# A change to a kernel

A Trainium2 kernel in raw Bass. Each change is traced through the code before it is run; then its result is given, and at the end why.

## The inputs

From the reference program:

~~~python
kernel_name = 'mk_recurrent_d1_jaxref_r8_9c4b99'
~~~

The reference program's inputs, by name, type and shape:

~~~text
L0_attn_u: float32 [2, 1024, 512]
L0_attn_Lambda_ri: float32 [64, 2]
L0_attn_p_ri: float32 [64, 2]
L0_attn_q_ri: float32 [64, 2]
L0_attn_Vc_ri: float32 [64, 64, 2]
L0_attn_Ct_ri: float32 [1, 64, 2]
L0_attn_Bp: float32 [64, 1]
L0_attn_D: float32 [1]
L0_attn_log_step: float32 [1]
L0_ffn_w1: float32 [1376, 512]
L0_ffn_w3: float32 [1376, 512]
L0_ffn_w2: float32 [512, 1376]
L0_ffn_lora_A1: float32 [16, 512]
L0_ffn_lora_B1: float32 [1376, 16]
L0_ffn_lora_A3: float32 [16, 512]
L0_ffn_lora_B3: float32 [1376, 16]
L0_ffn_lora_A2: float32 [16, 1376]
L0_ffn_lora_B2: float32 [512, 16]
~~~

## The kernel

This version passes the check below. Parts that the changes do not touch are left out, as marked.

~~~python
from contextlib import ExitStack
import numpy as np
import concourse.bass as bass
from concourse import mybir
ALU = mybir.AluOpType
ACT = mybir.ActivationFunctionType
F32 = mybir.dt.float32
F32R = mybir.dt.float32r
P = 128
D = 512
HID = 1376
R = 16
LORA_SCALE = 2.0
ROWS = 2048
NS = 64
BLK = 512
NBLK = ROWS // BLK
RT = BLK // P
DC = D // P
HT = (HID + P - 1) // P
EPS = 1e-5
COS, MASK, SIGN, MINUS_HALF, EULER, MINUS_ONE, EPSILON, EYE = 0, 4, 6, 7, 9, 10, 14, 16
MINUS_LOG_STEP, TWO_OVER_STEP, MINUS_RE, MINUS_IM = 0, 1, 2, 3
def hs(j):
    return min(P, HID - j * P)
PAIRED_FROM = 3
def group(t):
    if t < PAIRED_FROM:
        return t, hs(t)
    t0 = t - (t - PAIRED_FROM) % 2
    return t0, hs(t0) + hs(t0 + 1)
def group_end(t):
    return t if t < PAIRED_FROM else group(t)[0] + 1
def part_chunks(t):
    if t < PAIRED_FROM:
        return range(DC)
    h = t - group(t)[0]
    return range(h * DC // 2, (h + 1) * DC // 2)
def part_cols(t):
    return len(part_chunks(t)) * group(t)[1]
LINE = 256
def tile_units(t0):
    return -(-group(t0)[1] * 4 // LINE) * LINE // 4
def w13_starts():
    at, top = {}, 0
    for t0 in sorted({group(t)[0] for t in range(HT)}):
        for kind in (1, 3):
            at[kind, t0] = top
            top += 2 * DC * tile_units(t0) * 4
    return at, top
W13_AT, W13_BYTES = w13_starts()
PART_AT = [sum(part_cols(u) for u in range(t)) for t in range(HT)]
ST_COLS = 2 * D + HID
MV_COLS = 2 * HID + D
LORA_COLS = ST_COLS + MV_COLS
A_COL = {1: 0, 3: D, 2: 2 * D}
B_COL = {1: ST_COLS, 3: ST_COLS + HID, 2: ST_COLS + 2 * HID}
FIRST_COLS = {1: 2 * D, 3: 2 * D + 2 * P, 2: 2 * D + 5 * P}
LORA_FIRST = 3 * D + 5 * P
LANES_ST, LANES_MV = ST_COLS * R // P, MV_COLS * R // P
STACK = ((1, 0), (0, 1), (0, 0))
STACK_STEP = P // R
PLAIN = {1: 1, 3: 1, 2: 0}
A_FIRST = {1: 0, 3: D, 2: 2 * D + 4 * P}
FOLD_FIRST = [(1, 0), (3, 0), (1, 1), (3, 1), (2, 0)]
def folds(place, j):
    if j == 0 or j == HT - 1:
        return []
    if j == 1:
        return {"gate": [(1, 2)], "up": [(3, 2), (1, 3)], "down": [(2, 1), (3, 3)]}[place]
    if place == "down":
        return [(2, j)] if j < HT - 2 else [(2, HT - 2), (2, HT - 1)]
    return [(1 if place == "gate" else 3, j + 2)] if j < HT - 2 else []
FOLDS = FOLD_FIRST + [f for j in range(HT) for p in ("gate", "up", "down") for f in folds(p, j)]
FOLD_NO = {f: n for n, f in enumerate(FOLDS)}
POOL_LO = [(3, 1), (1, 3), (3, 3), (3, 4)]
DVE_LO = [f for f in FOLDS if f not in POOL_LO]
NORM_AT_FIRST = {(HT - 1, "up"): (0,), (HT - 1, "down"): (1,), "out": (2, 3)}
SPLIT_AT_FIRST = {(HT - 1, "down"): (0,), "out": (1, 2, 3)}
NORM_AT = {(5, "down"): (0,), (6, "down"): (1,), (7, "down"): (2,), (8, "down"): (3,), "out": ()}
SPLIT_AT = {(6, "down"): (0,), (7, "down"): (1,), (8, "down"): (2,), (9, "down"): (3,), "out": ()}
MOMENTS_AT_FIRST = {(4, "down"): (0,), (5, "down"): (1,), (6, "down"): (2, 3)}
MOMENTS_AT = {(r, "down"): (r,) for r in range(RT)}
RECIPROCAL_AT = [(2, "down"), (3, "down")]
KAPPA_AT, KROW_AT = (5, "gate"), (6, "down")
TOEPLITZ_AT = (8, "up")
# ... lines 87 to 96 left out
def spare_table():
    table, count = {}, [0, 0]
    for n, use in enumerate(spare_uses()):
        table[use] = (n % 2, count[n % 2])
        count[n % 2] += 1
    for c in (0, 1):
        table["conv", 0, c] = (c, count[c])
    return table
SPARE = spare_table()
def spare(b, use, first):
    if first:
        return SPARE[use]
    bank, n = SPARE["conv", 0, use[2]]
    return bank, n + b
def s4_constants():
    L = D
# ... lines 113 to 115 left out
    half = np.pi * l / L
# ... lines 117 to 121 left out
    powers = np.tile([-0.5, -0.5, np.e, -1.0, -1.0, -1.0, -1.0, EPS, EPS], (P, 1))
# ... lines 123 to 129 left out
def build(nc, x, xT, w1, w3, w2, lora, lora_st, lora_mv, s4_lanes, s4_vc, s4_bp, s4_scalars, trig, lanes, dft, outT):
    ctx = ExitStack()
    with ctx:
        base = (nc.sbuf_base + 63) // 64 * 64
        def at(name, shape, off, dt=F32):
            return nc.alloc_sbuf_tensor_at(name, shape, dt, offset=base + off)
        top = [0]
        def put(name, shape, dt=F32, line=32):
            off = (top[0] + line - 1) // line * line
            top[0] = off + int(np.prod(shape[1:])) * 4
            return at(name, shape, off, dt)
# ... lines 141 to 149 left out
        xn_off = top[0]
        xn = put("xn", [P, RT, D])
        g = put("g", [P, BLK])
        tz = put("tz", [P, D])
        lane_c = put("lane_c", [P, EYE + P])
        lane_d = put("lane_d", [P, 8])
        stats = put("stats", [P, 2, 6])
        moments = put("moments", [P, 4, 2])
        scales = put("scales", [P, 2, RT])
        bp_sb = put("bp_sb", [NS, 1])
        scal = put("scal", [P, 2])
        small = put("small", [P, 4])
        bvec = put("bvec", [P, 2])
        vmat = put("vmat", [P, 8])
        vtmp = put("vtmp", [P, 16])
        kap = put("kap", [P, 4, 8])
        cplx = put("cplx", [P, 12, 4])
        coef = put("coef", [P, 4])
        assert base + top[0] <= nc.sbuf_usable_end
        xnt = at("normal_rows", [P, 2, 2, DC, BLK], xt_off)
        raw = at("raw", [P, 6, BLK], xt_off + 2 * DC * BLK * 4)
        lr = at("lora_first", [R, LORA_FIRST], W13_AT[1, 7])
        spread = at("lora_spread", [P, LANES_ST + LANES_MV], W13_AT[3, 3])
        spread_hl = at("lora_spread_split", [P, 2, LANES_ST + LANES_MV], W13_AT[1, 5], F32R)
        s4_tile = 5
        top[0] = w2f_off + s4_tile * 2 * D * 4
        trig_sb = put("trig_sb", [P, 2, D])
        den_re = put("den_re", [P, D])
# ... lines 178 to 193 left out
        k_dram = nc.dram_tensor("k_scratch", [P, P + D], F32, kind="Internal")
        scales_dram = nc.dram_tensor("scales_scratch", [2, BLK], F32, kind="Internal")
        def bank(name):
            return ctx.enter_context(nc.psum_tensor(name, [P, BLK], F32))
        h1, h3 = bank("h1"), bank("h3")
# ... lines 199 to 201 left out
        OUT_ORDER = (3, 2, 1, 0)
        def sem(name):
            return ctx.enter_context(nc.semaphore(name))
        x_in = [sem(f"x_in{i}") for i in range(RT)]
        rows_in = [sem(f"rows_in{i}") for i in range(2)]
        raw_in = [sem(f"raw_in{i}") for i in range(6)]
        lora_in, const_in = sem("lora_in"), sem("const_in")
        spread_in, stack_in, stack_cleared = sem("spread_in"), sem("stack_in"), sem("stack_cleared")
        s4_in, bvec_in, dft_in = sem("s4_in"), sem("bvec_in"), sem("dft_in")
        res0_in, res_in = sem("res0_in"), sem("res_in")
        scale_rows_in, tz_in = sem("scale_rows_in"), sem("tz_in")
        out_done, scales_stored, k_stored = sem("out_done"), sem("scales_stored"), sem("k_stored")
        stats_done, stats_seen, moments_ready = sem("stats_done"), sem("stats_seen"), sem("moments_ready")
        eps_added, rstd_ready, shift_step, shift_ready = map(sem, ("eps_added", "rstd_ready", "shift_step", "shift_ready"))
        xn_ready, xt_turned = sem("xn_ready"), sem("xt_turned")
        scaled, normed = sem("scaled"), sem("normed")
        xhi_done, xlo_done = sem("xhi_done"), sem("xlo_done")
        fold_ready, fold_added, whi_done = sem("fold_ready"), sem("fold_added"), sem("whi_done")
        wlo_done, wlo_pool = sem("wlo_done"), sem("wlo_pool")
        spread_hi, spread_lo = sem("spread_hi"), sem("spread_lo")
        spare_free = [sem("spare_free0"), sem("spare_free1")]
        h1_ready, h3_ready, silu_done, g_done = map(sem, ("h1_ready", "h3_ready", "silu_done", "g_done"))
        ghi_done, glo_done, g_used = map(sem, ("ghi_done", "glo_done", "g_used"))
        g_cleared, table_loaded = sem("g_cleared"), sem("table_loaded")
        conv_ready, f_ready, gate_done, conv_used, res_done = map(
            sem, ("conv_ready", "f_ready", "gate_done", "conv_used", "res_done"))
        small_ready, den_ready, mag_ready, inv_ready, res_ready = map(
            sem, ("small_ready", "den_ready", "mag_ready", "inv_ready", "res_ready"))
# ... lines 230 to 235 left out
        def w13_tile(kind, j, hl):
            t0 = group(j)[0]
            n = DC * tile_units(t0)
            s = W13_AT[kind, t0] // 4 + hl * n
            u = (j - t0) * P
            return w13[:, s:s + n].rearrange("p (c u) -> p c u", c=DC)[:, :, u:u + P]
        def folded(kind, j, hl):
            if kind == 2:
                return w2f[0:hs(j), j, hl, :]
            t0, units = group(j)
            n = DC * tile_units(t0)
            s = W13_AT[kind, t0] // 4 + hl * n
            chunks = part_chunks(j)
            return w13[:, s:s + n].rearrange("p (c u) -> p c u", c=DC)[:, chunks[0]:chunks[-1] + 1, 0:units]
        def raw_slot(kind, j):
            return (kind - 1) * 2 + j % 2
        def raw_tile(kind, j):
            s = raw_slot(kind, j)
            if kind == 2:
                return raw[0:hs(j), s, :]
            return raw[:, s, 0:part_cols(j)].rearrange("p (c u) -> p c u", u=group(j)[1])
        def fold_cols(kind, j):
            return D if kind == 2 else part_cols(j)
        def wait_split(eng, kind, j):
            if (kind, j) in POOL_LO:
                eng.wait_ge(wlo_pool, POOL_LO.index((kind, j)) + 1)
            else:
                eng.wait_ge(wlo_done, DVE_LO.index((kind, j)) + 1)
        def resid(par, c):
            return xres[:, bass.ds(par * half_res + c * BLK, BLK)]
        def row_tile(b, r):
            if isinstance(b, int) and b < 2:
                return (xn, rows_1)[b][:, r, :]
            return rows_next[:, r % 2, :]
        def wait_residual(eng, b):
            if isinstance(b, int) and b == 0:
                eng.wait_ge(res0_in, 16)
            else:
                eng.wait_ge(res_in, 16 * b)
        def wait_group(eng, kind, j):
            for t in range(group(j)[0], group_end(j) + 1):
                wait_split(eng, kind, t)
        block = ctx.enter_context(nc.Block())
        @block.sync
        def _(sync):
            def load_rows(b, pair):
                src = x[bass.ds(b * BLK, BLK), :].rearrange("(p r) d -> p r d", r=RT)[:, 2 * pair:2 * pair + 2, :]
                if isinstance(b, int) and b < 2:
                    dst = rows_1[:, 2 * pair:2 * pair + 2, :]
                else:
                    sync.wait_ge(stats_done, b * RT + 2 * pair)
                    dst = rows_next[:, :, :]
                sync.dma_start(dst, src).then_inc(rows_in[pair], 16)
            def spread_scales(b):
                sync.wait_ge(shift_ready, (b + 1) * (RT // 2))
                sync.dma_start(scales_dram[:, :].rearrange("k (p r) -> p k r", r=RT), scales[:, :, :]) \
                    .then_inc(scales_stored, 16)
                sync.wait_ge(scales_stored, 16 * b)
                row = bass.AP(tensor=scales_dram, offset=0, ap=[[0, P], [BLK, 2], [1, BLK]])
                sync.dma_start(scale_rows[:, :, :], row).then_inc(scale_rows_in, 16)
            def load_raw(kind, j):
                if j >= 2:
                    wait_split(sync, kind, j - 2)
                if kind == 2:
                    src = w2[j * P:j * P + hs(j), :]
                else:
                    src = (w1 if kind == 1 else w3)[:, PART_AT[j]:PART_AT[j] + part_cols(j)]
                s = raw_slot(kind, j)
                dst = raw[0:hs(j), s, :] if kind == 2 else raw[:, s, 0:part_cols(j)]
                sync.dma_start(dst, src).then_inc(raw_in[s], 16)
            def load_residual(b, par):
                dst = xres[:, bass.ds(par * half_res, DC * BLK)].rearrange("p (c r) -> p c r", c=DC)
                src = xT[:, :, bass.ds(b * BLK, BLK)]
                sync.dma_start(dst, src).then_inc(res0_in if isinstance(b, int) and b == 0 else res_in, 16)
            def store(b, par):
                for n, c in enumerate(OUT_ORDER):
                    sync.wait_ge(res_done, b * DC + n + 1)
                    sync.dma_start(outT[c * P:(c + 1) * P, bass.ds(b * BLK, BLK)], resid(par, c)).then_inc(out_done, 16)
            def load_tile(r):
                sync.dma_start(xn[:, r, :], x[r * P:(r + 1) * P, :]).then_inc(x_in[r], 16)
            load_tile(0)
            sync.dma_start(lr[:, :], lora).then_inc(lora_in, 16)
            load_tile(1)
            sync.dma_start(lane_c[:, :], lanes).then_inc(const_in, 16)
            load_raw(1, 0)
            load_tile(2)
            load_tile(3)
            load_raw(3, 0)
            sync.dma_start(spread[:, 0:LANES_ST], lora_st).then_inc(spread_in, 16)
            sync.dma_start(spread[:, LANES_ST:LANES_ST + LANES_MV], lora_mv).then_inc(spread_in, 16)
            for kind, j in FOLD_FIRST[2:]:
                load_raw(kind, j)
            sync.dma_start(lane_d[:, :], s4_lanes).then_inc(s4_in, 16)
            sync.dma_start(scal[:, :], s4_scalars.to_broadcast([P, 2])).then_inc(s4_in, 16)
# ... lines 330 to 334 left out
            sync.wait_ge(spread_lo, 1)
            sync.wait_ge(stack_cleared, 2)
            for n, (st, mv) in enumerate(STACK):
                for hl, cols, lane_cols in ((st, slice(0, ST_COLS), slice(0, LANES_ST)),
                                            (mv, slice(ST_COLS, LORA_COLS), slice(LANES_ST, LANES_ST + LANES_MV))):
                    sync.dma_start(lst[n:P:STACK_STEP, cols].bitcast(F32).rearrange("r (k c) -> r k c", k=P // R),
                                   spread_hl[:, hl, lane_cols].bitcast(F32)).then_inc(stack_in, 16)
            early = [(1, 2), (3, 2), (1, 3), (3, 3)]
            for kind, j in early:
# ... lines 344 to 349 left out
            load_rows(1, 1)
            sync.wait_ge(xt_turned, RT)
            load_residual(1, 1)
            for kind, j in later[6:]:
# ... lines 354 to 368 left out
        def _(act):
            def fold_hi(kind, j):
                act.wait_ge(fold_added, FOLD_NO[kind, j] + 1)
                if (kind, j) == (1, rows_tile):
                    act.wait_ge(stats_done, 2 * RT)
                nc.scalar.copy(folded(kind, j, 0), raw_tile(kind, j)).then_inc(whi_done, 1)
            def rows_hi(r):
                act.wait_ge(xt_turned, r + 1)
                nc.scalar.copy(xt[:, 0, 0, :, r * P:(r + 1) * P],
                               f[r][:, :].rearrange("p (c u) -> p c u", c=DC)).then_inc(xhi_done, 1)
            def next_hi(b, c, par):
                act.wait_ge(normed, (b - 1) * DC + c + 1)
                nc.scalar.copy(xt[:, par, 0, c, :], xnt[:, par, 1, c, :]).then_inc(xhi_done, 1)
            def hidden(b, j):
                t = b * HT + j
                act.wait_ge(h1_ready, t + 1)
                if not (isinstance(b, int) and t == 0):
                    act.wait_ge(glo_done, t)
                nc.scalar.activation(g[:, :], h1[:, :], ACT.Silu).then_inc(silu_done, 1)
            def hidden_hi(b, j):
                t = b * HT + j
                act.wait_ge(g_done, t + 1)
                if j > 0:
                    act.wait_ge(g_used, b * (HT - 1) + j)
                elif not isinstance(b, int) or b > 0:
                    act.wait_ge(f_ready, b * DC)
                nc.scalar.copy(ghl[:, 0, :], g[:, :]).then_inc(ghi_done, 1)
            def rows_norm(r):
                act.wait_ge(shift_ready, r // 2 + 1)
                nc.scalar.activation(xn[:, r, :], xn[:, r, :], ACT.Identity, bias=scales[:, 1, r:r + 1],
                                     scale=scales[:, 0, r:r + 1]).then_inc(xn_ready, 1)
            def out_gate(b):
                for n, c in enumerate(OUT_ORDER):
                    e = b * DC + n
                    act.wait_ge(f_ready, e + 1)
                    if n >= 2 or not isinstance(b, int) or b > 0:
                        act.wait_ge(res_done, e - 1)
                    nc.scalar.activation(gate[:, n % 2, :], f[c][:, :], ACT.Silu).then_inc(gate_done, 1)
            def body(b, par_next, first, last):
                norm_at = NORM_AT_FIRST if first else NORM_AT
                for j in range(HT):
                    for place in ("gate", "up", "down"):
                        if place == "gate" and not (first and j == 0):
                            hidden(b, j)
                        if first:
                            for kind, t in folds(place, j):
                                fold_hi(kind, t)
                        if place == "up":
                            hidden_hi(b, j)
                        for c in () if last else norm_at.get((j, place), ()):
                            next_hi(b + 1, c, par_next)
                        if first and (j, place) == (1, "gate"):
                            act.wait_ge(s4_in, 16 * 3)
                            act.wait_ge(small_ready, 1)
                            for out, trig_row, n in ((den_re, 1, MINUS_RE), (den_im, 1, MINUS_IM), (res, 0, TWO_OVER_STEP)):
                                nc.scalar.activation(out[:, :], trig_sb[:, trig_row, :], ACT.Identity,
                                                     scale=small[:, n:n + 1]).then_inc(den_ready, 1)
                        if first and (j, place) == KAPPA_AT:
                            act.wait_ge(kappa_ready, 1)
                            nc.scalar.copy(kap[:, :, :], sp[SPARE[("kappa",)][0]][:, 0:32].rearrange("p (c k) -> p c k", c=4)) \
                                .then_inc(kappa_copied, 1)
                            act.wait_ge(kappa_copied, 1)
                            act.sem_inc(spare_free[SPARE[("kappa",)][0]], 1)
                        if first and (j, place) == KROW_AT:
                            act.wait_ge(krow_ready, 1)
                            nc.scalar.copy(even_odd[:, :, :],
                                           sp[SPARE[("krow",)][0]][:, :].rearrange("p (a t) -> p a t", a=2)) \
                                .then_inc(krow_copied, 1)
                            act.wait_ge(krow_copied, 1)
                            act.sem_inc(spare_free[SPARE[("krow",)][0]], 1)
                        if first and (j, place) == TOEPLITZ_AT:
                            act.wait_ge(tz_in, 16)
                            nc.scalar.copy(tzs[:, 0, :], tz[:, :]).then_inc(tz_hi, 1)
                for c in () if last else norm_at["out"]:
                    next_hi(b + 1, c, par_next)
                out_gate(b)
            act.wait_ge(g_cleared, 1)
            nc.scalar.activation(g[:, P:P + 1], g[:, 0:1], ACT.Silu).then_inc(table_loaded, 1)
            nc.scalar.copy(lst[:, ST_COLS:LORA_COLS], g[:, 0:1].to_broadcast([P, MV_COLS])).then_inc(stack_cleared, 1)
            rows_norm(0)
            rows_norm(1)
            fold_hi(1, 0)
            rows_hi(0)
            rows_hi(1)
            rows_norm(2)
            rows_norm(3)
            fold_hi(3, 0)
            rows_hi(2)
            rows_hi(3)
            act.wait_ge(spread_in, 32)
            nc.scalar.copy(spread_hl[:, 0, :], spread[:, :]).then_inc(spread_hi, 1)
            fold_hi(1, 1)
            hidden(0, 0)
            fold_hi(3, 1)
            fold_hi(2, 0)
            act.wait_ge(b_ready, 1)
            nc.scalar.copy(bvec[:, :], sp[SPARE[("B",)][0]][:, 0:2]).then_inc(b_copied, 1)
            act.wait_ge(b_copied, 1)
            act.sem_inc(spare_free[SPARE[("B",)][0]], 1)
            body(0, 1, True, False)
            with act.Fori(1, NBLK - 1) as b:
                body(b, (b + 1) % 2, False, False)
            body(NBLK - 1, None, False, True)
        @block.vector
        def _(dve):
            def fold_add(kind, j):
                n = FOLD_NO[kind, j]
                bk = SPARE["fold", (kind, j)][0]
                dve.wait_ge(raw_in[raw_slot(kind, j)], 16 * (j // 2 + 1))
                dve.wait_ge(fold_ready, n + 1)
                rt = raw_tile(kind, j)
                low = sp[bk][0:rt.shape[0], 0:fold_cols(kind, j)]
                if kind != 2:
                    low = low.rearrange("p (c u) -> p c u", u=group(j)[1])
                nc.vector.scalar_tensor_tensor(out=rt, in0=low,
                                               scalar=LORA_SCALE, in1=rt, op0=ALU.mult, op1=ALU.add) \
                    .then_inc(fold_added, 1)
                dve.wait_ge(fold_added, n + 1)
                dve.sem_inc(spare_free[bk], 1)
            def fold_lo(kind, j):
                if (kind, j) in POOL_LO:
                    return
                dve.wait_ge(whi_done, FOLD_NO[kind, j] + 1)
                nc.vector.tensor_tensor(folded(kind, j, 1), raw_tile(kind, j), folded(kind, j, 0).bitcast(F32),
                                        ALU.subtract).then_inc(wlo_done, 1)
            def rows_moments(b, r):
                i = b * RT + r
                if isinstance(b, int) and b == 0:
                    dve.wait_ge(x_in[r], 16)
                else:
                    dve.wait_ge(rows_in[r // 2], 16 * b)
                nc.vector.bn_stats(stats[:, r % 2, :], row_tile(b, r)).then_inc(stats_done, 1)
                dve.wait_ge(stats_done, i + 1)
                dve.sem_inc(stats_seen, 1)
                nc.vector.bn_aggr(moments[:, r, :], stats[:, r % 2, :]).then_inc(moments_ready, 1)
            def rows_lo(r):
                dve.wait_ge(xhi_done, r + 1)
                nc.vector.tensor_tensor(xt[:, 0, 1, :, r * P:(r + 1) * P],
                                        f[r][:, :].rearrange("p (c u) -> p c u", c=DC),
                                        xt[:, 0, 0, :, r * P:(r + 1) * P].bitcast(F32),
                                        ALU.subtract).then_inc(xlo_done, 1)
            def next_shift(b, c, par):
                dve.wait_ge(scaled, (b - 1) * DC + c + 1)
                part = xnt[:, par, 1, c, :]
                nc.vector.tensor_tensor(part, part, scale_rows[:, 1, :], ALU.add).then_inc(normed, 1)
            def next_lo(b, c, par):
                dve.wait_ge(xhi_done, b * DC + c + 1)
                nc.vector.tensor_tensor(xt[:, par, 1, c, :], xnt[:, par, 1, c, :],
                                        xt[:, par, 0, c, :].bitcast(F32), ALU.subtract).then_inc(xlo_done, 1)
            def hidden_mul(b, j):
                t = b * HT + j
                dve.wait_ge(silu_done, t + 1)
                dve.wait_ge(h3_ready, t + 1)
                nc.vector.tensor_tensor(g[:, :], g[:, :], h3[:, :], ALU.mult).then_inc(g_done, 1)
            def hidden_lo(b, j):
                t = b * HT + j
                dve.wait_ge(ghi_done, t + 1)
                nc.vector.tensor_tensor(ghl[:, 1, :], g[:, :], ghl[:, 0, :].bitcast(F32),
                                        ALU.subtract).then_inc(glo_done, 1)
            def out_sum(b, par):
                for n, c in enumerate(OUT_ORDER):
                    e = b * DC + n
                    dve.wait_ge(gate_done, e + 1)
                    dve.wait_ge(conv_ready, e + 1)
                    nc.vector.tensor_tensor(gate[:, n % 2, :], gate[:, n % 2, :], conv[c][:, :], ALU.mult) \
                        .then_inc(conv_used, 1)
                    dve.wait_ge(conv_used, e + 1)
                    if c < 2:
                        dve.sem_inc(spare_free[c], 1)
                    wait_residual(dve, b)
                    nc.vector.tensor_tensor(resid(par, c), resid(par, c), gate[:, n % 2, :], ALU.add) \
                        .then_inc(res_done, 1)
            def body(b, par, par_next, first, last):
                norm_at = NORM_AT_FIRST if first else NORM_AT
                split_at = SPLIT_AT_FIRST if first else SPLIT_AT
                moments_at = MOMENTS_AT_FIRST if first else MOMENTS_AT
                late = []
                for j in range(HT):
                    for place in ("gate", "up", "down"):
                        if place == "up" and not (first and j == 0):
                            hidden_mul(b, j)
                        if first:
                            now = folds(place, j)
                            for f_ in late:
                                fold_lo(*f_)
                            for f_ in now:
                                fold_add(*f_)
                            for f_ in now[:-1]:
                                fold_lo(*f_)
                            late = now[-1:]
                        if place == "up":
                            hidden_lo(b, j)
                        if first and (j, place) in RECIPROCAL_AT:
                            n = RECIPROCAL_AT.index((j, place))
                            dve.wait_ge(mag_ready, 1)
                            part = mag[:, n * D // len(RECIPROCAL_AT):(n + 1) * D // len(RECIPROCAL_AT)]
                            nc.vector.reciprocal(part, part).then_inc(inv_ready, 1)
                        for c in () if last else norm_at.get((j, place), ()):
                            next_shift(b + 1, c, par_next)
                        for c in () if last else split_at.get((j, place), ()):
                            next_lo(b + 1, c, par_next)
                        for r in () if last else moments_at.get((j, place), ()):
                            rows_moments(b + 1, r)
                if not last:
                    for c in norm_at["out"]:
                        next_shift(b + 1, c, par_next)
                    for c in split_at["out"]:
                        next_lo(b + 1, c, par_next)
                out_sum(b, par)
            nc.vector.memset(g[:, 0:P], 0.0).then_inc(g_cleared, 1)
            rows_moments(0, 0)
            rows_moments(0, 1)
            rows_moments(0, 2)
            fold_add(1, 0)
            rows_moments(0, 3)
            fold_lo(1, 0)
            rows_lo(0)
            rows_lo(1)
            fold_add(3, 0)
            fold_lo(3, 0)
            rows_lo(2)
            rows_lo(3)
            fold_add(1, 1)
            fold_lo(1, 1)
            fold_add(3, 1)
            fold_lo(3, 1)
            hidden_mul(0, 0)
            fold_add(2, 0)
            fold_lo(2, 0)
            body(0, 0, 1, True, False)
            with dve.Fori(1, NBLK - 1) as b:
                body(b, b % 2, (b + 1) % 2, False, False)
            body(NBLK - 1, (NBLK - 1) % 2, None, False, True)
        @block.tensor
        def _(pe):
            def take(b, use, first):
                bk, n = spare(b, use, first)
                if not isinstance(n, int) or n > 0:
                    pe.wait_ge(spare_free[bk], n)
                return sp[bk]
            def fold(kind, j):
                bankt = take(0, ("fold", (kind, j)), True)
                plain = j <= PLAIN[kind]
                a, bc = (A_FIRST[kind], FIRST_COLS[kind]) if plain else (A_COL[kind], B_COL[kind])
                fac = lr if plain else lst
                if (kind, j) == (1, PLAIN[1] + 1):
                    pe.wait_ge(stack_in, 2 * len(STACK) * 16)
                if kind == 2:
                    mm = pe.matmul(bankt[0:hs(j), :], fac[:, a + j * P:a + j * P + hs(j)], fac[:, bc:bc + D],
                                   start=True, stop=True)
                else:
                    t0, units = group(j)
                    for n, c in enumerate(part_chunks(j)):
                        mm = pe.matmul(bankt[:, n * units:(n + 1) * units], fac[:, a + c * P:a + (c + 1) * P],
                                       fac[:, bc + t0 * P:bc + t0 * P + units], start=True, stop=True)
                mm.then_inc(fold_ready, 1)
            def turn_rows(r):
                pe.wait_ge(xn_ready, r + 1)
                for c in range(DC):
                    mm = pe.transpose(f[r][:, c * P:(c + 1) * P], xn[:, r, c * P:(c + 1) * P], lane_c[:, EYE:EYE + P])
                mm.then_inc(xt_turned, 1)
            def three(out, w, m, start, stop):
                pe.matmul(out, w[1], m[0], start=start, stop=False)
                pe.matmul(out, w[0], m[1], start=False, stop=False)
                return pe.matmul(out, w[0], m[0], start=False, stop=stop)
            def hidden(b, par, j, kind, out, rows=slice(0, BLK)):
                for c in range(DC):
                    if j == 0 and kind == 1 and not (isinstance(b, int) and b == 0):
                        pe.wait_ge(xlo_done, b * DC + c + 1)
                    mm = three(out[:, rows], [w13_tile(kind, j, hl)[:, c, :] for hl in (0, 1)],
                               [xt[:, par, hl, c, rows] for hl in (0, 1)], c == 0, c == DC - 1)
                return mm
            def keep_busy(n):
                for _ in range(n):
                    pe.matmul(h1[:, 0:P], g[:, 0:P], g[:, 0:P], start=True, stop=True)
            def start():
                lo, hi = slice(0, BLK // 2), slice(BLK // 2, BLK)
                pe.wait_ge(g_cleared, 1)
                keep_busy(7)
                pe.wait_ge(lora_in, 16)
                fold(1, 0)
                fold(3, 0)
                keep_busy(1)
                pe.wait_ge(const_in, 16)
                turn_rows(0)
                turn_rows(1)
                keep_busy(2)
                pe.wait_ge(whi_done, 1)
                pe.wait_ge(xhi_done, RT // 2)
                for c in range(DC):
                    pe.matmul(h1[:, lo], w13_tile(1, 0, 0)[:, c, :], xt[:, 0, 0, c, lo], start=(c == 0), stop=False)
                wait_split(pe, 1, 0)
                pe.wait_ge(xlo_done, RT // 2)
                for c in range(DC):
                    pe.matmul(h1[:, lo], w13_tile(1, 0, 1)[:, c, :], xt[:, 0, 0, c, lo], start=False, stop=False)
                    pe.matmul(h1[:, lo], w13_tile(1, 0, 0)[:, c, :], xt[:, 0, 1, c, lo], start=False, stop=(c == DC - 1))
                turn_rows(2)
                turn_rows(3)
                wait_split(pe, 3, 0)
                hidden(0, 0, 0, 3, h3, lo)
                fold(1, 1)
                pe.wait_ge(xlo_done, RT)
                hidden(0, 0, 0, 1, h1, hi).then_inc(h1_ready, 1)
                fold(3, 1)
                hidden(0, 0, 0, 3, h3, hi).then_inc(h3_ready, 1)
                fold(2, 0)
                bankt = take(0, ("B",), True)
                pe.wait_ge(bvec_in, 32)
                for ri in range(2):
                    mm = pe.matmul(bankt[:, ri:ri + 1], vc_sb[:, ri * P:(ri + 1) * P], bp_sb[:, :], start=True, stop=True)
                mm.then_inc(b_ready, 1)
            def down_wait(b, j):
                t = b * HT + j
                pe.wait_ge(ghi_done, t + 1)
                pe.wait_ge(glo_done, t + 1)
                if j == 0 and (not isinstance(b, int) or b > 0):
                    pe.wait_ge(gate_done, b * DC)
            def down_chunk(j, c):
                return three(f[c][:, :], [w2f[:, j, hl, c * P:(c + 1) * P] for hl in (0, 1)],
                             [ghl[:, hl, :] for hl in (0, 1)], j == 0, j == HT - 1)
            def down(b, j):
                down_wait(b, j)
                for c in range(DC):
                    mm = down_chunk(j, c)
                mm.then_inc(g_used, 1)
# ... lines 694 to 725 left out
            def body(b, par, first):
                if first:
                    start()
                for j in range(1 if first else 0, HT):
                    t = b * HT + j
                    if first:
                        wait_group(pe, 1, j)
                    if j > 0:
                        pe.wait_ge(silu_done, t)
                    else:
                        pe.wait_ge(conv_used, (b - 1) * DC + 1)
                    if first and j == HT - 1:
                        pe.wait_ge(pads_cleared, 3)
                    hidden(b, par, j, 1, h1).then_inc(h1_ready, 1)
                    if first:
                        extras(j, "gate")
                    if first:
                        wait_group(pe, 3, j)
                    if j > 0:
                        pe.wait_ge(g_done, t)
                    else:
                        pe.wait_ge(conv_used, (b - 1) * DC + 2)
                    hidden(b, par, j, 3, h3).then_inc(h3_ready, 1)
                    if first:
                        extras(j, "up")
                    if j > 0:
                        if first:
                            wait_split(pe, 2, j - 1)
                        down(b, j - 1)
                    if first:
                        extras(j, "down")
                if first:
                    pe.wait_ge(tz_lo, 1)
                    wait_split(pe, 2, HT - 1)
                for n, c in enumerate(OUT_ORDER):
                    if n < DC - 1:
                        convolve(b, par, c, first)
                    if n == 0:
                        down_wait(b, HT - 1)
                    down_chunk(HT - 1, c).then_inc(f_ready, 1)
                    if n == DC - 1:
                        convolve(b, par, c, first)
# ... lines 768 to 771 left out
        def _(pool):
            steps = [0]
            def then(ins):
                steps[0] += 1
                ins.then_inc(s4_step, 1)
                pool.wait_ge(s4_step, steps[0])
            def ts(out, a, scalar, op):
                return nc.gpsimd.tensor_scalar(out, a, scalar, None, op)
            def tt(out, a, c, op):
                return nc.gpsimd.tensor_tensor(out, a, c, op)
            def rows_rstd(b, r):
                two, n = slice(r, r + 2), b * (RT // 2) + r // 2 + 1
                pool.wait_ge(moments_ready, b * RT + r + 2)
                tt(scales[:, 0, two], moments[:, two, 1], lane_c[:, EPSILON:EPSILON + 2], ALU.add).then_inc(eps_added, 1)
                pool.wait_ge(eps_added, n)
                tt(scales[:, 0, two], scales[:, 0, two], lane_c[:, MINUS_HALF:MINUS_HALF + 2], ALU.pow) \
                    .then_inc(rstd_ready, 1)
                pool.wait_ge(rstd_ready, n)
                tt(scales[:, 1, two], moments[:, two, 0], scales[:, 0, two], ALU.mult).then_inc(shift_step, 1)
                pool.wait_ge(shift_step, n)
                tt(scales[:, 1, two], scales[:, 1, two], lane_c[:, MINUS_ONE:MINUS_ONE + 2], ALU.mult) \
                    .then_inc(shift_ready, 1)
            def next_scale(b, par):
                pool.wait_ge(scale_rows_in, 16 * b)
                pool.wait_ge(res_in, 16 * b)
                for c in range(DC):
                    tt(xnt[:, par, 1, c, :], resid(par, c), scale_rows[:, 0, :], ALU.mult).then_inc(scaled, 1)
            nc.gpsimd.memset(lst[:, 0:ST_COLS].bitcast(F32), 0.0).then_inc(stack_cleared, 1)
            pool.wait_ge(const_in, 16)
            for r in range(0, RT, 2):
                rows_rstd(0, r)
            def fold_lo(kind, j):
                pool.wait_ge(whi_done, FOLD_NO[kind, j] + 1)
                tt(folded(kind, j, 1), raw_tile(kind, j), folded(kind, j, 0).bitcast(F32), ALU.subtract) \
                    .then_inc(wlo_pool, 1)
                pool.wait_ge(wlo_pool, POOL_LO.index((kind, j)) + 1)
            pool.wait_ge(spread_hi, 1)
            tt(spread_hl[:, 1, :], spread[:, :], spread_hl[:, 0, :].bitcast(F32), ALU.subtract).then_inc(spread_lo, 1)
            pool.wait_ge(spread_lo, 1)
            fold_lo(3, 1)
            pool.wait_ge(s4_in, 16 * 3)
            then(ts(small[:, MINUS_LOG_STEP:MINUS_LOG_STEP + 1], scal[:, 1:2], -1.0, ALU.mult))
            then(tt(small[:, TWO_OVER_STEP:TWO_OVER_STEP + 1], lane_c[:, EULER:EULER + 1],
                    small[:, MINUS_LOG_STEP:MINUS_LOG_STEP + 1], ALU.pow))
            then(ts(small[:, TWO_OVER_STEP:TWO_OVER_STEP + 1], small[:, TWO_OVER_STEP:TWO_OVER_STEP + 1], 2.0, ALU.mult))
            then(ts(small[:, MINUS_RE:MINUS_IM + 1], lane_d[:, 0:2], -1.0, ALU.mult))
            pool.sem_inc(small_ready, 1)
            pool.wait_ge(den_ready, 3)
            then(tt(den_im[:, :], den_im[:, :], res[:, :], ALU.add))
            then(tt(mag[:, :], den_re[:, :], den_re[:, :], ALU.mult))
            then(tt(res[:, :], den_im[:, :], den_im[:, :], ALU.mult))
            tt(mag[:, :], mag[:, :], res[:, :], ALU.add).then_inc(mag_ready, 1)
            for kind, j in POOL_LO[1:]:
                fold_lo(kind, j)
            then(ts(vtmp[:, 0:1], lane_d[:, 3:4], lane_c[:, SIGN:SIGN + 1], ALU.mult))
            then(ts(vtmp[:, 1:2], lane_d[:, 5:6], lane_c[:, SIGN:SIGN + 1], ALU.mult))
            pool.wait_ge(b_copied, 1)
            v = vmat[:, :].rearrange("p (k r) -> p k r", r=2)
            for ui, (ua, ub) in enumerate([(lane_d[:, 4:5], vtmp[:, 1:2]), (lane_d[:, 2:3], vtmp[:, 0:1])]):
# ... lines 831 to 849 left out
            def cmul(re, im, a, c, t0, t1):
                then(tt(t0, a[0], c[0], ALU.mult))
                then(tt(t1, a[1], c[1], ALU.mult))
                then(tt(re, t0, t1, ALU.subtract))
                then(tt(t0, a[0], c[1], ALU.mult))
                then(tt(t1, a[1], c[0], ALU.mult))
                then(tt(im, t0, t1, ALU.add))
# ... lines 857 to 875 left out
            tt(coef[:, 0:2], q[8][:, 0:2], q[0][:, 0:2], ALU.subtract).then_inc(coef_ready, 1)
            tt(coef[:, 2:4], q[1][:, 0:2], q[9][:, 2:4], ALU.add).then_inc(coef_ready, 1)
            then(nc.gpsimd.memset(krow[:, 0:P], 0.0))
            pool.wait_ge(krow_copied, 1)
            then(tt(krow[:, P:P + D // 2], even_odd[:, 0, :], even_odd[:, 1, :], ALU.add))
            then(tt(krow[:, P + D - 1:P + D // 2 - 1:-1], even_odd[:, 0, :], even_odd[:, 1, :], ALU.subtract))
            tt(krow[:, P:P + 1], krow[:, P:P + 1], scal[:, 0:1], ALU.add).then_inc(krow_done, 1)
            pool.wait_ge(krow_done, 1)
            pool.dma_start(k_dram[:, :], krow[:, :]).then_inc(k_stored, 16)
            pool.wait_ge(k_stored, 16)
            shifted = bass.AP(tensor=k_dram, offset=P, ap=[[P + D - 1, P], [1, D]])
            pool.dma_start(tz[:, :], shifted).then_inc(tz_in, 16)
            pool.wait_ge(xn_ready, RT)
            rows_rstd(1, 0)
            pool.wait_ge(tz_hi, 1)
# ... lines 891 to 893 left out
            for kind in (1, 3):
                s, n = W13_AT[kind, t0] // 4, 2 * DC * tile_units(t0)
                pad = w13[:, s:s + n].rearrange("p (q u) -> p q u", q=2 * DC)[:, :, units:2 * P]
                nc.gpsimd.memset(pad.bitcast(F32), 0.0).then_inc(pads_cleared, 1)
                pool.wait_ge(pads_cleared, kind // 2 + 1)
            nc.gpsimd.memset(w2f[hs(HT - 1):P, HT - 1, :, :].bitcast(F32), 0.0).then_inc(pads_cleared, 1)
            pool.wait_ge(pads_cleared, 3)
            pool.wait_ge(wlo_done, len(DVE_LO))
# ... lines 902 to 907 left out
def kernel(L0_attn_u, L0_attn_Lambda_ri, L0_attn_p_ri, L0_attn_q_ri, L0_attn_Vc_ri, L0_attn_Ct_ri, L0_attn_Bp,
# ... lines 909 to 915 left out
    def turned_tiles(w):
        wt = _np.asarray(w).T.reshape(DC, P, HID)
        parts = [wt[part_chunks(t)[0]:part_chunks(t)[-1] + 1, :, group(t)[0] * P:group(t)[0] * P + group(t)[1]]
                 for t in range(HT)]
        return _np.concatenate([p_.transpose(1, 0, 2).reshape(P, -1) for p_ in parts], axis=1)
# ... lines 921 to 946 left out
    args = [nc.dram_tensor(f"{k}_dram", a.shape, _mybir.dt.from_np(a.dtype), kind="ExternalInput").ap()
            for k, a in arrays.items()]
    args.append(nc.dram_tensor("outT_dram", (D, ROWS), F32, kind="ExternalOutput").ap())
# ... lines 950 to 953 left out
~~~

## The check

Each version is built for the chip and then run in the instruction-level simulator with its race detector on. The run must end, and the outputs must be finite and agree with the reference within bounds. A version can fail by a data race, a semaphore race, a deadlock, NaN or inf, wrong values, a read of memory that it has not written, or a refusal by the build. The simulator fills memory that was never written with NaN and refuses most reads of bytes that still belong to an earlier tile.

## Change 1, to the kernel above

~~~diff
--- before.py
+++ after.py
@@ -73,7 +73,7 @@
     return [(1 if place == "gate" else 3, j + 2)] if j < HT - 2 else []
 FOLDS = FOLD_FIRST + [f for j in range(HT) for p in ("gate", "up", "down") for f in folds(p, j)]
 FOLD_NO = {f: n for n, f in enumerate(FOLDS)}
-POOL_LO = [(3, 1), (1, 3), (3, 3), (3, 4)]
+POOL_LO = [(3, 0), (3, 1), (1, 3), (3, 3), (3, 4)]
 DVE_LO = [f for f in FOLDS if f not in POOL_LO]
 NORM_AT_FIRST = {(HT - 1, "up"): (0,), (HT - 1, "down"): (1,), "out": (2, 3)}
 SPLIT_AT_FIRST = {(HT - 1, "down"): (0,), "out": (1, 2, 3)}
@@ -159,6 +159,7 @@
         bp_sb = put("bp_sb", [NS, 1])
         scal = put("scal", [P, 2])
         small = put("small", [P, 4])
+        half = put("half", [P, 1])
         bvec = put("bvec", [P, 2])
         vmat = put("vmat", [P, 8])
         vtmp = put("vtmp", [P, 16])
@@ -168,7 +169,7 @@
         assert base + top[0] <= nc.sbuf_usable_end
         xnt = at("normal_rows", [P, 2, 2, DC, BLK], xt_off)
         raw = at("raw", [P, 6, BLK], xt_off + 2 * DC * BLK * 4)
-        lr = at("lora_first", [R, LORA_FIRST], W13_AT[1, 7])
+        lr = at("lora_first", [P, LORA_FIRST], W13_AT[1, 7])
         spread = at("lora_spread", [P, LANES_ST + LANES_MV], W13_AT[3, 3])
         spread_hl = at("lora_spread_split", [P, 2, LANES_ST + LANES_MV], W13_AT[1, 5], F32R)
         s4_tile = 5
@@ -213,6 +214,8 @@
         out_done, scales_stored, k_stored = sem("out_done"), sem("scales_stored"), sem("k_stored")
         stats_done, stats_seen, moments_ready = sem("stats_done"), sem("stats_seen"), sem("moments_ready")
         eps_added, rstd_ready, shift_step, shift_ready = map(sem, ("eps_added", "rstd_ready", "shift_step", "shift_ready"))
+        first_eps, first_rstd, first_shift = sem("first_eps"), sem("first_rstd"), sem("first_shift")
+        half_set, factors_dve, factors_pool = sem("half_set"), sem("factors_dve"), sem("factors_pool")
         xn_ready, xt_turned = sem("xn_ready"), sem("xt_turned")
         scaled, normed = sem("scaled"), sem("normed")
         xhi_done, xlo_done = sem("xhi_done"), sem("xlo_done")
@@ -287,7 +290,7 @@
                     dst = rows_next[:, :, :]
                 sync.dma_start(dst, src).then_inc(rows_in[pair], 16)
             def spread_scales(b):
-                sync.wait_ge(shift_ready, (b + 1) * (RT // 2))
+                sync.wait_ge(shift_ready, b * (RT // 2))
                 sync.dma_start(scales_dram[:, :].rearrange("k (p r) -> p k r", r=RT), scales[:, :, :]) \
                     .then_inc(scales_stored, 16)
                 sync.wait_ge(scales_stored, 16 * b)
@@ -314,11 +317,11 @@
             def load_tile(r):
                 sync.dma_start(xn[:, r, :], x[r * P:(r + 1) * P, :]).then_inc(x_in[r], 16)
             load_tile(0)
-            sync.dma_start(lr[:, :], lora).then_inc(lora_in, 16)
-            load_tile(1)
+            load_raw(1, 0)
             sync.dma_start(lane_c[:, :], lanes).then_inc(const_in, 16)
-            load_raw(1, 0)
-            load_tile(2)
+            sync.wait_ge(factors_dve, 1)
+            sync.wait_ge(factors_pool, 1)
+            sync.dma_start(lr[0:R, :], lora).then_inc(lora_in, 16)
             load_tile(3)
             load_raw(3, 0)
             sync.dma_start(spread[:, 0:LANES_ST], lora_st).then_inc(spread_in, 16)
@@ -394,7 +397,7 @@
                     act.wait_ge(f_ready, b * DC)
                 nc.scalar.copy(ghl[:, 0, :], g[:, :]).then_inc(ghi_done, 1)
             def rows_norm(r):
-                act.wait_ge(shift_ready, r // 2 + 1)
+                act.wait_ge(first_shift, r + 1)
                 nc.scalar.activation(xn[:, r, :], xn[:, r, :], ACT.Identity, bias=scales[:, 1, r:r + 1],
                                      scale=scales[:, 0, r:r + 1]).then_inc(xn_ready, 1)
             def out_gate(b):
@@ -442,29 +445,31 @@
                 for c in () if last else norm_at["out"]:
                     next_hi(b + 1, c, par_next)
                 out_gate(b)
+            for r in (1, 2):
+                act.dma_start(xn[:, r, :], x[r * P:(r + 1) * P, :]).then_inc(x_in[r], 16)
             act.wait_ge(g_cleared, 1)
             nc.scalar.activation(g[:, P:P + 1], g[:, 0:1], ACT.Silu).then_inc(table_loaded, 1)
             nc.scalar.copy(lst[:, ST_COLS:LORA_COLS], g[:, 0:1].to_broadcast([P, MV_COLS])).then_inc(stack_cleared, 1)
             rows_norm(0)
             rows_norm(1)
+            rows_hi(0)
             fold_hi(1, 0)
-            rows_hi(0)
             rows_hi(1)
+            act.wait_ge(spread_in, 32)
+            nc.scalar.copy(spread_hl[:, 0, :], spread[:, :]).then_inc(spread_hi, 1)
+            fold_hi(3, 0)
             rows_norm(2)
+            fold_hi(1, 1)
             rows_norm(3)
-            fold_hi(3, 0)
+            fold_hi(3, 1)
             rows_hi(2)
             rows_hi(3)
-            act.wait_ge(spread_in, 32)
-            nc.scalar.copy(spread_hl[:, 0, :], spread[:, :]).then_inc(spread_hi, 1)
-            fold_hi(1, 1)
-            hidden(0, 0)
-            fold_hi(3, 1)
             fold_hi(2, 0)
             act.wait_ge(b_ready, 1)
             nc.scalar.copy(bvec[:, :], sp[SPARE[("B",)][0]][:, 0:2]).then_inc(b_copied, 1)
             act.wait_ge(b_copied, 1)
             act.sem_inc(spare_free[SPARE[("B",)][0]], 1)
+            hidden(0, 0)
             body(0, 1, True, False)
             with act.Fori(1, NBLK - 1) as b:
                 body(b, (b + 1) % 2, False, False)
@@ -501,6 +506,10 @@
                 dve.wait_ge(stats_done, i + 1)
                 dve.sem_inc(stats_seen, 1)
                 nc.vector.bn_aggr(moments[:, r, :], stats[:, r % 2, :]).then_inc(moments_ready, 1)
+            def rows_first(r):
+                rows_moments(0, r)
+                dve.wait_ge(moments_ready, r + 1)
+                nc.vector.tensor_scalar(scales[:, 0, r:r + 1], moments[:, r, 1:2], EPS, None, ALU.add).then_inc(first_eps, 1)
             def rows_lo(r):
                 dve.wait_ge(xhi_done, r + 1)
                 nc.vector.tensor_tensor(xt[:, 0, 1, :, r * P:(r + 1) * P],
@@ -576,25 +585,24 @@
                         next_lo(b + 1, c, par_next)
                 out_sum(b, par)
             nc.vector.memset(g[:, 0:P], 0.0).then_inc(g_cleared, 1)
-            rows_moments(0, 0)
-            rows_moments(0, 1)
-            rows_moments(0, 2)
+            nc.vector.memset(lr[:, 0:LORA_FIRST // 2], 0.0).then_inc(factors_dve, 1)
+            rows_first(0)
+            rows_first(1)
+            rows_first(2)
             fold_add(1, 0)
-            rows_moments(0, 3)
+            rows_first(3)
+            fold_add(3, 0)
+            rows_lo(0)
             fold_lo(1, 0)
-            rows_lo(0)
             rows_lo(1)
-            fold_add(3, 0)
-            fold_lo(3, 0)
+            fold_add(1, 1)
+            fold_add(3, 1)
+            fold_lo(1, 1)
+            fold_add(2, 0)
             rows_lo(2)
             rows_lo(3)
-            fold_add(1, 1)
-            fold_lo(1, 1)
-            fold_add(3, 1)
-            fold_lo(3, 1)
+            fold_lo(2, 0)
             hidden_mul(0, 0)
-            fold_add(2, 0)
-            fold_lo(2, 0)
             body(0, 0, 1, True, False)
             with dve.Fori(1, NBLK - 1) as b:
                 body(b, b % 2, (b + 1) % 2, False, False)
@@ -644,39 +652,37 @@
             def start():
                 lo, hi = slice(0, BLK // 2), slice(BLK // 2, BLK)
                 pe.wait_ge(g_cleared, 1)
-                keep_busy(7)
+                keep_busy(11)
                 pe.wait_ge(lora_in, 16)
                 fold(1, 0)
-                fold(3, 0)
-                keep_busy(1)
                 pe.wait_ge(const_in, 16)
                 turn_rows(0)
+                fold(3, 0)
                 turn_rows(1)
-                keep_busy(2)
+                fold(1, 1)
+                fold(3, 1)
                 pe.wait_ge(whi_done, 1)
                 pe.wait_ge(xhi_done, RT // 2)
                 for c in range(DC):
                     pe.matmul(h1[:, lo], w13_tile(1, 0, 0)[:, c, :], xt[:, 0, 0, c, lo], start=(c == 0), stop=False)
+                fold(2, 0)
+                turn_rows(2)
                 wait_split(pe, 1, 0)
                 pe.wait_ge(xlo_done, RT // 2)
                 for c in range(DC):
                     pe.matmul(h1[:, lo], w13_tile(1, 0, 1)[:, c, :], xt[:, 0, 0, c, lo], start=False, stop=False)
                     pe.matmul(h1[:, lo], w13_tile(1, 0, 0)[:, c, :], xt[:, 0, 1, c, lo], start=False, stop=(c == DC - 1))
-                turn_rows(2)
                 turn_rows(3)
-                wait_split(pe, 3, 0)
-                hidden(0, 0, 0, 3, h3, lo)
-                fold(1, 1)
-                pe.wait_ge(xlo_done, RT)
-                hidden(0, 0, 0, 1, h1, hi).then_inc(h1_ready, 1)
-                fold(3, 1)
-                hidden(0, 0, 0, 3, h3, hi).then_inc(h3_ready, 1)
-                fold(2, 0)
                 bankt = take(0, ("B",), True)
                 pe.wait_ge(bvec_in, 32)
                 for ri in range(2):
                     mm = pe.matmul(bankt[:, ri:ri + 1], vc_sb[:, ri * P:(ri + 1) * P], bp_sb[:, :], start=True, stop=True)
                 mm.then_inc(b_ready, 1)
+                wait_split(pe, 3, 0)
+                hidden(0, 0, 0, 3, h3, lo)
+                pe.wait_ge(xlo_done, RT)
+                hidden(0, 0, 0, 1, h1, hi).then_inc(h1_ready, 1)
+                hidden(0, 0, 0, 3, h3, hi).then_inc(h3_ready, 1)
             def down_wait(b, j):
                 t = b * HT + j
                 pe.wait_ge(ghi_done, t + 1)
@@ -780,7 +786,7 @@
             def tt(out, a, c, op):
                 return nc.gpsimd.tensor_tensor(out, a, c, op)
             def rows_rstd(b, r):
-                two, n = slice(r, r + 2), b * (RT // 2) + r // 2 + 1
+                two, n = slice(r, r + 2), (b - 1) * (RT // 2) + r // 2 + 1
                 pool.wait_ge(moments_ready, b * RT + r + 2)
                 tt(scales[:, 0, two], moments[:, two, 1], lane_c[:, EPSILON:EPSILON + 2], ALU.add).then_inc(eps_added, 1)
                 pool.wait_ge(eps_added, n)
@@ -796,10 +802,18 @@
                 pool.wait_ge(res_in, 16 * b)
                 for c in range(DC):
                     tt(xnt[:, par, 1, c, :], resid(par, c), scale_rows[:, 0, :], ALU.mult).then_inc(scaled, 1)
+            nc.gpsimd.memset(lr[:, LORA_FIRST // 2:LORA_FIRST], 0.0).then_inc(factors_pool, 1)
+            pool.wait_ge(factors_pool, 1)
             nc.gpsimd.memset(lst[:, 0:ST_COLS].bitcast(F32), 0.0).then_inc(stack_cleared, 1)
+            nc.gpsimd.memset(half[:, :], -0.5).then_inc(half_set, 1)
+            pool.wait_ge(half_set, 1)
+            for r in range(RT):
+                pool.wait_ge(first_eps, r + 1)
+                tt(scales[:, 0, r:r + 1], scales[:, 0, r:r + 1], half[:, :], ALU.pow).then_inc(first_rstd, 1)
+                pool.wait_ge(first_rstd, r + 1)
+                nc.gpsimd.tensor_scalar(scales[:, 1, r:r + 1], moments[:, r, 0:1], scales[:, 0, r:r + 1], -1.0,
+                                        ALU.mult, ALU.mult).then_inc(first_shift, 1)
             pool.wait_ge(const_in, 16)
-            for r in range(0, RT, 2):
-                rows_rstd(0, r)
             def fold_lo(kind, j):
                 pool.wait_ge(whi_done, FOLD_NO[kind, j] + 1)
                 tt(folded(kind, j, 1), raw_tile(kind, j), folded(kind, j, 0).bitcast(F32), ALU.subtract) \
@@ -808,6 +822,7 @@
             pool.wait_ge(spread_hi, 1)
             tt(spread_hl[:, 1, :], spread[:, :], spread_hl[:, 0, :].bitcast(F32), ALU.subtract).then_inc(spread_lo, 1)
             pool.wait_ge(spread_lo, 1)
+            fold_lo(3, 0)
             fold_lo(3, 1)
             pool.wait_ge(s4_in, 16 * 3)
             then(ts(small[:, MINUS_LOG_STEP:MINUS_LOG_STEP + 1], scal[:, 1:2], -1.0, ALU.mult))
@@ -821,7 +836,7 @@
             then(tt(mag[:, :], den_re[:, :], den_re[:, :], ALU.mult))
             then(tt(res[:, :], den_im[:, :], den_im[:, :], ALU.mult))
             tt(mag[:, :], mag[:, :], res[:, :], ALU.add).then_inc(mag_ready, 1)
-            for kind, j in POOL_LO[1:]:
+            for kind, j in POOL_LO[2:]:
                 fold_lo(kind, j)
             then(ts(vtmp[:, 0:1], lane_d[:, 3:4], lane_c[:, SIGN:SIGN + 1], ALU.mult))
             then(ts(vtmp[:, 1:2], lane_d[:, 5:6], lane_c[:, SIGN:SIGN + 1], ALU.mult))
~~~

### Trace

1. Hunks, in order.
 - `POOL_LO` gains (3,0) in front, so `DVE_LO` loses it.
 - New [P,1] buffer `half`. `lr` grows from R to P partitions at the same offset.
 - Six new semaphores: first_eps, first_rstd, first_shift, half_set, factors_dve, factors_pool.
 - `spread_scales` waits `b * (RT // 2)` on shift_ready.
 - Sync: load order changes, with two waits before the `lora` load into `lr[0:R, :]`; tiles 1 and 2 move to ACT.
 - ACT: `rows_norm` waits first_shift; the prologue is reordered; `hidden(0, 0)` moves after the B copy.
 - DVE: `rows_first` is added, half of `lr` is cleared, the prologue is reordered.
 - PE: `start()` is reordered.
 - Pool: `rows_rstd` counts from block 1; the other half of `lr` is cleared; per-row rstd loop; `fold_lo(3, 0)`; `POOL_LO[2:]`.

2. Split counts. `FOLDS` starts (1,0),(3,0),(1,1),(3,1),(2,0). `DVE_LO` now starts (1,0),(1,1),(2,0), and DVE calls `fold_lo` in that order. Pool calls (3,0),(3,1), then `POOL_LO[2:]` = (1,3),(3,3),(3,4), meeting wlo_pool 1 to 5. `wait_split(3,0)` waits wlo_pool 1, `wait_split(3,1)` 2, `wait_split(2,0)` wlo_done 3. The raw slot reload `load_raw(3, 2)` uses `wait_split(sync, 3, 0)`, so it follows Pool's read. The counts agree.

3. `lr` and its clear. LORA_FIRST = 1536 + 640 = 2176, so 8704 bytes per partition, unchanged. HT is 11 and a pair tile takes 2·4·256·4 = 8192 bytes, so `lr` covers tile (1,7) and the first 512 bytes of (3,7). `fold` now contracts over 128 rows through `fac[:, ...]`; are rows 16 to 127 written? DVE clears columns 0:1088 and Pool 1088:2176, on all partitions. `sync.wait_ge(factors_dve, 1)` and the matching Pool wait precede the DMA into rows 0:16, and PE waits `lora_in, 16`. Every byte is written before a matmul, and the zero rows add nothing. The later folds into (1,7) and (3,7) come after all five plain folds, since their fold_ready counts come later on PE. No overlap in time remains.

4. x tiles. Sync loads 0 and 3, ACT loads 1 and 2. Each `x_in[r]` has one DMA of 16, and `rows_moments(0, r)` waits it. DMA from ACT is a legal hardware descriptor path; the Trainium skill's DMA page states that SP and ACT both have it. `load_raw(1, 0)` has no wait since j < 2.

5. Scale chain, r = 0. DVE: bn_stats, wait stats_done 1, bn_aggr, wait `moments_ready, 1`, then `tensor_scalar(scales[:, 0, 0:1], moments[:, 0, 1:2], EPS, ...)` raises first_eps. Pool waits first_eps 1, raises it to `half` = -0.5 (written, half_set waited), waits first_rstd 1, then computes mean·rstd·(-1) into `scales[:, 1, 0:1]`, raising first_shift. ACT waits first_shift 1. For r = 3 all the counts are 4. The scalar is a [P,1] fp32 SBUF operand, and Pool touches no PSUM. The result equals the former mean·rstd times `lane_c` MINUS_ONE.

6. Can block 1's statistics overtake block 0's? DVE rewrites `moments[:, 0]` only at (4, "down"). Before that, `rows_lo(3)` waits xhi_done 4, which follows xt_turned 4, xn_ready 4 and first_shift 4, so Pool's reads are finished. For `scales`, Pool waits `xn_ready, RT` before `rows_rstd(1, 0)`, and ACT's reads are over then.

7. Rebased counters. eps_added, rstd_ready, shift_step and shift_ready no longer count block 0. For b=1: r=0 gives n=1, r=2 gives n=2; b=3, r=2 gives 6. `spread_scales(1)` waits 2, b=3 waits 6. `rows_norm`, the other printed user of shift_ready, moved to first_shift. The calls in the left-out Pool and Sync lines are unseen; the visible one passes b=1.

8. Spare banks. `spare_uses` is left out. PE used to take (1,0),(3,0),(1,1),(3,1),(2,0),B and still does, so whatever numbering held before still holds. DVE `fold_add` and ACT `fold_hi` follow the same FOLD_NO order 0 to 4, so fold_ready, fold_added and whi_done count correctly.

9. Is there a cycle in the prologue? With alternating banks:
 - PE fold(1,0) needs lora_in. `turn_rows(0)` needs ACT's `rows_norm(0)`, which needs Pool and `rows_first(0)`.
 - PE fold(3,0), then `turn_rows(1)`. fold(1,1) needs `fold_add(1, 0)`; DVE reaches that after tile 2's moments.
 - fold(3,1) needs `fold_add(3, 0)`, which follows `rows_first(3)` and fold_ready 2: both are available.
 - PE waits whi_done 1 and xhi_done 2. ACT gives rows_hi(0), fold_hi(1,0), rows_hi(1), needing only xt_turned 2 and fold_added 1.
 - fold(2,0) needs `fold_add(1, 1)`. DVE first does rows_lo(0), fold_lo(1,0), rows_lo(1), whose waits xhi_done 2 and whi_done 1 are met.
 The first half closes.

10. Second half. ACT waits spread_in 32; Sync issues those loads with no wait on ACT. fold_hi(3,0) needs fold_added 2, fold_hi(1,1) 3, fold_hi(3,1) 4: DVE reaches 4 with fold_ready 4. DVE fold_lo(1,1) needs whi_done 3, which also needs `rows_norm(2)`. PE's wait on wlo_done 1 and xlo_done 2 is met by DVE, so `turn_rows(3)` follows, then rows_hi(3) and fold_hi(2,0).

11. B. PE takes bank 1 after fold_add(3,1) and waits `bvec_in, 32`. Its loads are in left-out Sync lines, unchanged, ahead of the printed `spread_lo` wait. ACT copies B after b_ready, and PE goes on without waiting for ACT. `wait_split(3, 0)` needs Pool: spread_hi, then whi_done 2, both already given. xlo_done 4 follows rows_lo(3). Then h1_ready, `hidden(0, 0)`, h3_ready, `hidden_mul(0, 0)`. DVE's fold_lo(2,0) before it needs whi_done 5, which ACT gives before b_ready. No cycle.

12. PSUM. The h1 low half opens, and only sp and f banks are written before it closes. The high half's start then clears the bank's bits but not its data, and the closed low half accumulates no more. The Trainium skill's PSUM page says first_mm clears bits, not data. h3 goes low then high in the same way. `keep_busy(11)` writes h1 before its first real start. ACT reads h1 only after h1_ready, from the last high matmul.

13. xn, xt and raw. `rows_hi` and `rows_lo` write parity 0 of xt; raw starts after it, at `xt_off + 2 * DC * BLK * 4`. `rows_norm` rewrites xn in place after bn_stats, through first_eps and first_shift. g is overwritten by `hidden(0, 0)` only after PE's keep_busy reads, since MATMULs complete in program order. stack_cleared still gets one increment each from Pool and ACT.

14. Space grows by one 32-byte line for `half`; the total cannot be formed from the printed lines.

15. Weighing. No fault found. The riskiest new access is the 128-row contraction over `lr`; it closes by the two memsets and the Sync waits ahead of `lora_in`. What remains is unseen: left-out uses of the rebased counters and the bvec loads. The forecast is a pass.

Verdict before the run: it passes the check (chance of passing: 88 in 100).

### Result

The version passed the check. It also gave the right result on a Trainium2 chip.

## Why change 1 passed

A near version failed with a semaphore race:

~~~text
SemaphoreRace: Pool (I-2787) waits for semaphore $138 factors_cleared >= 1, which can be met by Pool (I-2785) (incremented it to 1) and also by DVE (I-789) (incremented it to 2): on hardware the wait may pass after either.
~~~

From that version to this one:

~~~diff
--- before.py
+++ after.py
@@ -216,5 +216,5 @@
         eps_added, rstd_ready, shift_step, shift_ready = map(sem, ("eps_added", "rstd_ready", "shift_step", "shift_ready"))
         first_eps, first_rstd, first_shift = sem("first_eps"), sem("first_rstd"), sem("first_shift")
-        half_set, factors_cleared = sem("half_set"), sem("factors_cleared")
+        half_set, factors_dve, factors_pool = sem("half_set"), sem("factors_dve"), sem("factors_pool")
         xn_ready, xt_turned = sem("xn_ready"), sem("xt_turned")
         scaled, normed = sem("scaled"), sem("normed")
@@ -320,5 +320,6 @@
             load_raw(1, 0)
             sync.dma_start(lane_c[:, :], lanes).then_inc(const_in, 16)
-            sync.wait_ge(factors_cleared, 2)
+            sync.wait_ge(factors_dve, 1)
+            sync.wait_ge(factors_pool, 1)
             sync.dma_start(lr[0:R, :], lora).then_inc(lora_in, 16)
             load_tile(3)
@@ -585,5 +586,5 @@
                 out_sum(b, par)
             nc.vector.memset(g[:, 0:P], 0.0).then_inc(g_cleared, 1)
-            nc.vector.memset(lr[:, 0:LORA_FIRST // 2], 0.0).then_inc(factors_cleared, 1)
+            nc.vector.memset(lr[:, 0:LORA_FIRST // 2], 0.0).then_inc(factors_dve, 1)
             rows_first(0)
             rows_first(1)
@@ -802,8 +803,7 @@
                 for c in range(DC):
                     tt(xnt[:, par, 1, c, :], resid(par, c), scale_rows[:, 0, :], ALU.mult).then_inc(scaled, 1)
-            nc.gpsimd.memset(lr[:, LORA_FIRST // 2:LORA_FIRST], 0.0).then_inc(factors_cleared, 1)
-            pool.wait_ge(factors_cleared, 1)
+            nc.gpsimd.memset(lr[:, LORA_FIRST // 2:LORA_FIRST], 0.0).then_inc(factors_pool, 1)
+            pool.wait_ge(factors_pool, 1)
             nc.gpsimd.memset(lst[:, 0:ST_COLS].bitcast(F32), 0.0).then_inc(stack_cleared, 1)
-            pool.wait_ge(stack_cleared, 1)
             nc.gpsimd.memset(half[:, :], -0.5).then_inc(half_set, 1)
             pool.wait_ge(half_set, 1)
~~~

The place that could most easily have broken is the widened `lr`: `fold` now contracts over 128 partitions through `fac[:, ...]`, while the DMA fills only `lr[0:R, :]`. Two memsets on two engines write the rest, and the DMA overwrites rows 0 to 15 of what they cleared, so it must follow both. `sync.wait_ge(factors_dve, 1)` and `sync.wait_ge(factors_pool, 1)` hold it back, and `pe.wait_ge(lora_in, 16)` holds back the matmuls.

The near version used one semaphore, `factors_cleared`, for both memsets. Sync's wait for 2 needed both increments, but `pool.wait_ge(factors_cleared, 1)` could be met by Pool's own increment or by DVE's. The message names exactly that: Pool I-2785 or DVE I-789. Pool's wait would then not prove that Pool's memset had finished. With one semaphore per memset, each wait of 1 has a single possible increment.

The rule, that a wait must not be satisfiable by different unordered increments, comes from the message. The near version also waited `stack_cleared` 1 on Pool, which ACT increments as well; that wait is gone here. The message does not name it, so a race there is likely but not shown by a run. The remaining wait, `sync.wait_ge(stack_cleared, 2)`, needs both increments.

The trace in hindsight. The forecast was right. Step 3 decided it: both memsets, both Sync waits, then `lora_in`. It did not ask whether one increment alone can meet each wait, which is what the near version broke; step 13 only counted the `stack_cleared` increments.

Step 9 says "fold(3,1) needs `fold_add(3, 0)`, which follows `rows_first(3)`"; true: outside DVE, `rows_first(3)` itself waits only for `x_in[3]`, loaded after the `lora` DMA, which waits on no PE work, and `fold_add(1, 0)`, ahead of it on DVE, needs only `fold(1, 0)` from PE.

Steps 7, 8 and 11 rested partly on left-out lines: the other `rows_rstd` and `spread_scales` calls, `spare_uses`, and the bvec loads. Step 9's "With alternating banks" is supported by `n % 2` in `spare_table`, though the uses themselves are unseen. The pass settles these doubts for the simulator; the chip run gave the right result.

To carry over. When a buffer's clearing is split between two engines, check that each wait of a small count can be met by one increment only: a shared semaphore suits a wait for the full sum, not one engine's wait for its own part, unless the other engine's increment is ordered after that wait or after the increment that it counts.
